# A change to a kernel

A Trainium2 kernel in raw Bass. Each change is traced through the code before it is run; then its result is given, and at the end why.

## The inputs

From the reference program:

~~~python
kernel_name = 'mk_prb_d1_jaxref_r4_d96c4e'
~~~

The reference program's inputs, by name, type and shape:

~~~text
L0_attn_x: float32 [8, 512, 256]
L0_attn_Wg: float32 [256, 256]
L0_attn_bg: float32 [256]
L0_attn_Wv: float32 [256, 256]
L0_attn_bv: float32 [256]
L0_attn_Wd: float32 [256, 256]
L0_attn_bd: float32 [256]
L0_ffn_Wg: float32 [8, 256]
L0_ffn_bg: float32 [8]
L0_ffn_bias: float32 [8]
L0_ffn_W1: float32 [8, 1024, 256]
L0_ffn_b1: float32 [8, 1024]
L0_ffn_W2: float32 [8, 256, 1024]
L0_ffn_b2: float32 [8, 256]
L0_ffn_Ws1: float32 [1024, 256]
L0_ffn_bs1: float32 [1024]
L0_ffn_Ws2: float32 [256, 1024]
L0_ffn_bs2: float32 [256]
~~~

## The kernel

This version passes the check below. Parts that the changes do not touch are left out, as marked.

~~~python
from contextlib import ExitStack, contextmanager
import concourse.bass as bass
from concourse import mybir
F32, F16, I32, U32 = mybir.dt.float32, mybir.dt.float16, mybir.dt.int32, mybir.dt.uint32
ALU, ACT, AX = mybir.AluOpType, mybir.ActivationFunctionType, mybir.AxisListType
P = 128
SEQS, SEQ, D, H, E = 8, 512, 256, 1024, 8
TOKENS = SEQS * SEQ
TPB = SEQ // P
KD, KH = D // P, H // P
ROWS, MID, LOW = 256, 128, 64
NA, NB, NC = 28, 8, 7
SLOTS = NA + NB + NC
FIRST = NA // 2
SIZES = (ROWS,) * FIRST + (MID,) + (ROWS, LOW, ROWS, MID) * (NC - 1) + (ROWS, ROWS, LOW, MID)
DEEP = 4
LIST = E * TOKENS + 4 * ROWS
NW = E + 1
HALF = KD * H
WSET = 4 * HALF
GATES = 3 * D
GCOL = GATES + E
XSCALE = 256.0
TOP = 2.0 ** 14
EXPONENT = 0x7F800000
SMALLEST = float(48 << 23)
EPS = 1e-5
SATURATED = 17.5
RING = 4
AHEAD = 3
PROJ = 6
WIDE = 2
WARM = 24
EVENTS = PROJ + KH
EV_A, H_A, S_A = SEQS * EVENTS, SEQS * KH, 2 * SEQS
UNITS = {ROWS: KH, MID: KH // 2, LOW: KH // 2}
COLUMN = {ROWS: 0, MID: NA, LOW: NA + NB}
assert [SIZES.count(r) for r in (ROWS, MID, LOW)] == [NA, NB, NC]
PER = 45
NPAR = 12
SPREAD = {None: (10, 11, 13, 14, 16, 18, 20), SEQS - 2: (9, 10, 11, 12, 13, 14, 15), SEQS - 1: (3, 4, 5, 5, 6, 7, 8)}
FIXED = NA - 1
TAIL = SLOTS - FIXED
FREE = -(-(TOKENS - (E - 1) * (ROWS - 1)) // ROWS)
class Slot:
    def __init__(self, n, c, rows, kth, unit, got, added):
        self.n, self.c, self.rows, self.kth, self.unit = n, c % DEEP, rows, kth, unit
        self.got, self.added = got, added
        self.column = kth + COLUMN[rows]
        self.u, self.units = c % 2, UNITS[rows]
        self.tiles, self.parts = max(rows // P, 1), min(rows, P)
def ahead(n, c):
    return Slot(n, c, ROWS, n, n * KH, (n - c % DEEP) * 8 + 32, (n - c % 2) * 16 + 32)
def order(n):
    if not 0 <= n < SLOTS:
        return None
    past = SIZES[:n]
    dmas = [16 * max(r // P, 1) for r in SIZES[:n + 1]]
    return Slot(n, n, SIZES[n], past.count(SIZES[n]), sum(UNITS[r] for r in past), sum(dmas[n % DEEP::DEEP]),
                sum(dmas[n % 2::2]))
def shares(s):
    return s.u if not isinstance(s.n, int) or s.n < FIRST else s.kth % 2 if s.rows == ROWS else 2 + (s.rows == LOW)
def preceding(s):
    return next((order(n) for n in range(s.n - 1, -1, -1) if shares(order(n)) == shares(s)), None)
class Tally:
    def __init__(self, eng, sem):
        self.eng, self.sem, self.base, self.k = eng, sem, 0, 0
    def mark(self, ins):
        ins.then_inc(self.sem, 1)
        self.k += 1
    def settle(self):
        self.eng.wait_ge(self.sem, self.base + self.k)
    @contextmanager
    def loop(self, trips, per):
        start = self.k
        assert not self.base
        with self.eng.Fori(0, trips) as i:
            self.base, self.k = i * per + start, 0
            yield i
            assert self.k == per, self.k
        self.base, self.k = 0, start + trips * per
def layer(nc, x, w1, w2, gates, b1, b2, gbias, sbias, out):
    ctx = ExitStack()
    with ctx:
        def sb(name, shape, dt):
            return ctx.enter_context(nc.sbuf_tensor(name, shape, dt))
        def sem(name):
            return ctx.enter_context(nc.semaphore(name))
        xhl_dram = nc.dram_tensor("xhl_rows", (TOKENS + ROWS, 2 * D), F16, kind="Internal").ap()
        list_dram = nc.dram_tensor("lists", (LIST, 2), U32, kind="Internal").ap()
        W = sb("W", [P, NW * WSET], F16)
        PT = sb("PT", [P, NW, NPAR], F32)
# ... lines 93 to 96 left out
        arena = sb("arena", [P, 7680], F32)
# ... lines 98 to 102 left out
        before = sb("before", [P, P], F16)
# ... lines 104 to 117 left out
        hhl = [arena[:, 1024 + i * ROWS:1024 + (i + 1) * ROWS].bitcast(F16).rearrange(
            "p (s n) -> p s n", s=2) for i in range(RING)]
        h32w = [arena[:, i * SEQ:(i + 1) * SEQ] for i in range(WIDE)]
        hhlw = [arena[:, 1024 + i * SEQ:1024 + (i + 1) * SEQ].bitcast(F16).rearrange("p (s n) -> p s n", s=2)
                for i in range(WIDE)]
        xt = [arena[:, 2048 + i * 1024:3072 + i * 1024] for i in range(2)]
        acc = arena[:, 4096:5120]
# ... lines 125 to 164 left out
        one = small[:, 192:200]
        top_z = small[:, 200:208].rearrange("p (k t) -> p k t", k=2)
        top_t = small[:, 208:216]
        best = small[:, 216:220]
        place_f = small[:, 220:228]
        scratch_a, scratch_p = small[:, 228:229], small[:, 230:232]
        shift = rt[:, 524:528]
        def table(a, b):
            return rt[:, a:b].rearrange("p (t e) -> p t e", e=E)
        z, eq, key, z2, pos, desc = (table(i * 32, i * 32 + 32) for i in range(6))
        oh = rt[:, 192:256].rearrange("p (k t e) -> p k t e", k=2, e=E)
        ohp = rt[:, 256:320].rearrange("p (k t e) -> p k t e", k=2, e=E)
        mask = rt[:, 320:336].bitcast(F16)
        starts, starts_i = rt[:, 340:340 + SLOTS], rt[:, 384:384 + SLOTS].bitcast(I32)
        addr, sets = rt[:, 384:384 + SLOTS], rt[:, 428:428 + SLOTS]
        ended = arena[:, 2048:2048 + FIXED * E].rearrange("p (i e) -> p i e", e=E)
        moved = arena[:, 2560:2560 + FIXED * E].rearrange("p (i e) -> p i e", e=E)
        late_ended, late_moved = (rt[:, i * TAIL * E:(i + 1) * TAIL * E].rearrange("p (i e) -> p i e", e=E)
                                  for i in range(2))
        mid_ended, mid_moved = (a.rearrange("p (i e) -> p i e", e=NB + 1) for a in (rt[:, 256:337], late[:, 0:81]))
        low_ended, low_moved = (late[:, 81 + i * NC * E:81 + (i + 1) * NC * E].rearrange("p (i e) -> p i e", e=E)
                                for i in range(2))
        bank = [ctx.enter_context(nc.psum_tensor(f"bank{i}", [P, 512], F32)) for i in range(8)]
        ps_e = bank[0:4]
        ps_y = bank[4:6]
        ps_t = bank[6]
        ps_t16 = ps_t[:, :].bitcast(F16)
        ps_low16 = [ps_e[i][:, :].bitcast(F16) for i in (3, 1)]
        ps_l = bank[7]
        x_in = [sem(f"x_in{i}") for i in range(2)]
        w_in = [[sem(f"w_in{l}{part}") for part in range(2)] for l in range(2)]
        gate_in, tab_in, bs2_in = sem("gate_in"), sem("tab_in"), sem("bs2_in")
        xhi_half, ghi_half, set_ok = sem("xhi_half"), sem("ghi_half"), sem("set_ok")
        const_ok = sem("const_ok")
        spare_ok = sem("spare_ok")
        spare_out = sem("spare_out")
        stage_used = [[sem(f"stage_used{l}{part}") for part in range(2)] for l in range(2)]
        gw_ok = sem("gw_ok")
        ssq_ok, norm_ok, scale_ok, whi_ok = sem("ssq_ok"), sem("norm_ok"), sem("scale_ok"), sem("whi_ok")
        var_ok, rs_ok, xs_ok, xhi_ok, xhl_ok = (sem(n) for n in ("var_ok", "rs_ok", "xs_ok", "xhi_ok", "xhl_ok"))
        b1_ok, iota_ok, bias_half = sem("b1_ok"), sem("iota_ok"), sem("bias_half")
        xhl_out = sem("xhl_out")
        xT_ps, xT_ok = sem("xT_ps"), sem("xT_ok")
        logit_ps, top_ok, tanh_ok, mask_ok, rank_ps = (
            sem(n) for n in ("logit_ps", "top_ok", "tanh_ok", "mask_ok", "rank_ps"))
        place_ok, entry_ok = sem("place_ok"), sem("entry_ok")
        list_out = [sem(f"list_out{i}") for i in range(2)]
        ev_ps, ev_act = sem("ev_ps"), sem("ev_act")
        hhl_ok, y_ps, y_ok = sem("hhl_ok"), sem("y_ps"), sem("y_ok")
        dec_ok = sem("dec_ok")
        scan_ok, scanT_ps, r_ok = sem("scan_ok"), sem("scanT_ps"), sem("r_ok")
        o_out = sem("o_out")
        route_ok = sem("route_ok")
        rows_list_in = [sem(f"rows_list_in{i}") for i in range(DEEP)]
        adds_list_in = [sem(f"adds_list_in{i}") for i in range(DEEP)]
        b2_in = [sem(f"b2_in{i}") for i in range(DEEP)]
        rows_in = [sem(f"rows_in{i}") for i in range(DEEP)]
        low_w1_in, low_w2_in, mid_w1_in = (sem(n) for n in ("low_w1_in", "low_w2_in", "mid_w1_in"))
        yT_ok, yT_ps, add_ok = sem("yT_ok"), sem("yT_ps"), sem("add_ok")
        rowsT_ps, rowsT_ok = sem("rowsT_ps"), sem("rowsT_ok")
        par_in = [sem(f"par_in{i}") for i in range(DEEP)]
        add_out = [sem(f"add_out{i}") for i in range(2)]
        dve_own, pool_own = sem("dve_own"), sem("pool_own")
        block = ctx.enter_context(nc.Block())
        x_v = x.rearrange("(b t p) d -> b p t d", t=TPB, p=P)
        xhl_v = xhl_dram[0:TOKENS].rearrange("(b t p) d -> b p t d", t=TPB, p=P)
        out_v = out[0:TOKENS].rearrange("(b t p) d -> b p t d", t=TPB, p=P)
        w1_v = w1.rearrange("e (c p) h -> e p c h", p=P)
        w2_v = w2.rearrange("e (j p) d -> e p j d", p=P)
        def chunks(ap, n):
            return ap.rearrange("p (t n) -> p t n", t=n)
        @block.sync
        def _(sp):
            def load_x(b):
                sp.dma_start(chunks(xt[b % 2], TPB), x_v[b]).then_inc(x_in[b % 2], 16)
            def load_w(layer_, part, n):
                c = (KD, KH)[layer_] // 2
                sp.dma_start(chunks(stage[layer_][:, part * HALF // 2:(part + 1) * HALF // 2], c),
                             (w1_v, w2_v)[layer_][n][:, part * c:(part + 1) * c, :]).then_inc(w_in[layer_][part], 16)
            load_x(0)
            sp.dma_start(chunks(graw, KD), gates.rearrange("(c p) n -> p c n", p=P)).then_inc(gate_in, 16)
            for l in range(2):
                for part in range(2):
                    load_w(l, part, 0)
            sp.dma_start(PT[:, :, 4:NPAR], b1).then_inc(tab_in, 16)
            sp.dma_start(gb, gbias[0].partition_broadcast(P)).then_inc(tab_in, 16)
            sp.dma_start(gb2, gbias[1].partition_broadcast(P)).then_inc(tab_in, 16)
# ... lines 252 to 261 left out
            def store_xhl(b):
                sp.wait_ge(xhl_ok, b + 1)
                sp.dma_start(xhl_v[b], xhl).then_inc(xhl_out, 16)
            def store_base(b):
                sp.wait_ge(y_ok, 2 * b + 2 + 2)
                sp.dma_start(out_v[b], chunks(acc, TPB)).then_inc(o_out, 16)
            def next_weights(n, l, part):
                sp.wait_ge(stage_used[l][part], n)
                load_w(l, part, n)
# ... lines 271 to 273 left out
            for b in range(SEQS):
# ... lines 275 to 286 left out
                if b == SEQS - 1:
# ... lines 288 to 292 left out
                    def set_of(s):
                        return sp.value_load(slot_set[0:1, bass.ds(s.column, 1)], min_val=0, max_val=NW - 1)
                    def load_list(s, to, landed, a=None):
                        if a is None:
                            a = sp.value_load(slot_at[0:1, bass.ds(s.column, 1)], min_val=0, max_val=LIST - s.rows)
                        sp.dma_start(to[s.c][0:s.parts, 0:s.tiles, :], list_dram[bass.ds(a, s.rows), :].rearrange(
                            "(p t) c -> p t c", t=s.tiles)).then_inc(landed[s.c], 16)
                    def set_values(s):
                        w = set_of(s)
                        sp.dma_start(par[s.c][:, :].unsqueeze(1), PT[:, bass.ds(w, 1), :]).then_inc(par_in[s.c], 16)
                        sp.dma_start(b2rows[s.c][:, :].unsqueeze(1), b2[bass.ds(w, 1), :].partition_broadcast(
                            P)).then_inc(b2_in[s.c], 16)
# ... lines 305 to 312 left out
            def rows_list(s, s4):
                sp.wait_ge(rows_in[s.c], s.got)
                load_list(s4, slot_rows, rows_list_in)
            def values_of(s, s2):
                if s.n < 2:
                    sp.wait_ge(o_out, 16 * SEQS)
                else:
                    sp.wait_ge(y_ok, s.n + S_A + 1)
                if s2.n == FREE:
                    sp.wait_ge(set_ok, NW)
                set_values(s2)
            def adds_list(s, s2):
                if s.n >= 2:
                    sp.wait_ge(add_out[s.u], s.added - 16 * s.tiles)
                load_list(s2, slot_adds, adds_list_in)
            def low_weights(s, l, used):
                if s.kth == 0:
                    for part in range(2):
                        sp.wait_ge(stage_used[l][part], NW)
                else:
                    sp.wait_ge(y_ps, used.unit + used.units + H_A + RING)
                sp.dma_start((low_w1, low_w2)[l], W[:, bass.ds(set_of(s) * WSET + l * 2 * HALF, 2 * HALF)]).then_inc(
                    (low_w1_in, low_w2_in)[l], 16)
            def mid_weights(s, used):
                if s.kth == 0:
                    sp.wait_ge(r_ok, 2 * SEQS)
                else:
                    sp.wait_ge(ev_ps, used.unit + used.units + EV_A)
                sp.dma_start(mid_w1, W[:, bass.ds(set_of(s) * WSET, 2 * HALF)]).then_inc(mid_w1_in, 16)
# ... lines 342 to 373 left out
        def _(pool):
            own = Tally(pool, pool_own)
            def made(ins):
                own.mark(ins)
            made(pool.memset(neghalf, -0.5))
# ... lines 379 to 390 left out
            def rstd(b):
                pool.wait_ge(var_ok, b + 1)
                made(pool.tensor_tensor(out=rs, in0=ve, in1=neghalf, op=ALU.pow))
                own.settle()
                pool.tensor_tensor(out=shift, in0=shift, in1=rs, op=ALU.mult).then_inc(rs_ok, 1)
            def fill_entries(b):
                u = b % 2
                if b >= 2:
                    pool.wait_ge(list_out[u], b // 2 * 2 * TPB * 16)
                for k in range(2):
                    v = entry[u][:, :].rearrange("p (k t c) -> p k t c", k=2, c=2)[:, k, :, 0]
                    pool.tensor_copy(v, token[:, b * TPB:(b + 1) * TPB]).then_inc(entry_ok, 1)
            def scatter(b, c):
                u = b % 2
                if c == 0:
                    pool.wait_ge(entry_ok, 2 * b + 2)
                    pool.wait_ge(place_ok, b + 1)
                else:
                    pool.wait_ge(ev_act, RING + b * EVENTS + SPREAD.get(b, SPREAD[None])[c - 1])
                pool.indirect_dma_start(
                    list_dram, bass.IndirectOffsetOnAxis(ap=place[u][:, c:c + 1], axis=0),
                    entry[u][:, 2 * c:2 * c + 2], None).then_inc(list_out[u], 16)
# ... lines 413 to 421 left out
            made(pool.iota(item_at_i[:, 1:NB + 1], pattern=[[MID, NB]], base=0, channel_multiplier=0))
            made(pool.iota(item_at_i[:, NB + 1:TAIL], pattern=[[LOW, NC]], base=0, channel_multiplier=0))
            own.settle()
            pool.nop().then_inc(iota_ok, 1)
# ... lines 426 to 440 left out
            def gather(s):
# ... lines 442 to 446 left out
                for t in range(s.tiles):
                    if s.n in (2, 3):
                        pool.wait_ge(ev_act, RING + EV_A + order(0).unit + 2 * (2 * s.n + t) - 7)
                    if s.rows == ROWS and s.n - DEEP >= FIRST + 1:
                        between = order(s.n - DEEP + 1)
                        pool.wait_ge(ev_act, RING + EV_A + between.unit + (4 if t else 1))
                    pool.indirect_dma_start(
                        xg[s.c][0:s.parts, t, :], None, xhl_dram,
                        bass.IndirectOffsetOnAxis(ap=slot_rows[s.c][0:s.parts, t, 0:1], axis=0)).then_inc(rows_in[s.c], 16)
            def scatter_add(s):
                if s.n:
                    pool.wait_ge(add_out[1 - s.u], order(s.n - 1).added)
                for t in range(s.tiles):
                    if t < s.tiles - 1:
                        pool.wait_ge(add_ok, s.kth + 1)
                    else:
                        pool.wait_ge(y_ok, S_A + s.n + 1 + 2)
                    pool.indirect_dma_start(
                        out, bass.IndirectOffsetOnAxis(ap=slot_adds[s.c][0:s.parts, t, 0:1], axis=0),
                        y_sb[shares(s)][0:s.parts, t * D:(t + 1) * D], None, compute_op=ALU.add).then_inc(add_out[s.u], 16)
# ... lines 467 to 477 left out
        def _(act):
            A = nc.scalar.activation
            def squares(n, l, part):
                act.wait_ge(w_in[l][part], n * 16 + 16)
                if (l, part) == (0, 0):
                    act.wait_ge(norm_ok, n + 1)
                o = n * WSET + l * 2 * HALF + part * HALF // 2
                ins = A(W[:, bass.ds(o, HALF // 2)], stage[l][:, part * HALF // 2:(part + 1) * HALF // 2],
                        ACT.Square, accum_out=ssq[:, 2 * l + part:2 * l + part + 1])
                if (l, part) == (1, 1):
                    ins.then_inc(ssq_ok, 1)
            def high_part(n, l, part):
                if (l, part) == (0, 0):
                    act.wait_ge(scale_ok, n + 2)
                    A(scratch_a, half[:, 0:1], ACT.Copy)
                o = n * WSET + l * 2 * HALF + part * HALF // 2
                ins = A(W[:, bass.ds(o, HALF // 2)], stage[l][:, part * HALF // 2:(part + 1) * HALF // 2],
                        ACT.Copy, scale=scl[:, l:l + 1])
                ins.then_inc(whi_ok, 1)
            def x_high(b):
                act.wait_ge(xs_ok, b)
                A(xhl[:, :, 0:D], chunks(xs, TPB), ACT.Copy).then_inc(xhi_ok, 1)
            def x_T(b, u, i):
                act.wait_ge(xT_ps, b * 2 + i + 1)
                A(xT[u][:, 2 * i:2 * i + 2, :], chunks(ps_t16, 2), ACT.Copy).then_inc(xT_ok, 1)
            def score(b):
                act.wait_ge(top_ok, b + 1)
                A(top_t, small[:, 200:208], ACT.Tanh, scale=0.5).then_inc(tanh_ok, 1)
            def projection(b, u, i):
                ch, g = divmod(i, 3)
                act.wait_ge(ev_ps, b * EVENTS + i + 1)
                if g == 0:
                    act.wait_ge(scanT_ps, b * 2 + 2)
                if i == 5:
                    act.wait_ge(scan_ok, b * 2 + 1)
                A((sg[ch], tv[ch], dec)[g], ps_e[(2 * u + i) % RING][:, :], ACT.Tanh,
                  bias=sbt[:, 2 * g + ch:2 * g + ch + 1], scale=(a_half, a_gate, a_half)[g]).then_inc(ev_act, 1)
            def gelu_wide(b, u, i):
                act.wait_ge(ev_ps, b * EVENTS + PROJ + i + 1)
                act.wait_ge(hhl_ok, b * KH + i + 1 + RING - WIDE)
                A(h32w[i % WIDE], ps_e[(2 * u + PROJ + i) % RING][:, :], ACT.Gelu, bias=PT[:, 0, 4 + i:5 + i],
                  scale=PT[:, 0, 0:1]).then_inc(ev_act, 1)
            def gelu(s, i, first=False):
                act.wait_ge(ev_ps, s.unit + i + EV_A + 1)
                act.wait_ge(hhl_ok, H_A + RING if first and i < RING else s.unit + i + H_A + 1)
                k, p, e = i % RING, par[s.c], KH // s.units
                r = s.rows if e > 1 else ROWS
                for jj in range(e):
                    c = slice(jj * r, (jj + 1) * r)
                    ins = A(h32[k][:, c], ps_e[k][:, c], ACT.Gelu, bias=p[:, 4 + e * i + jj:5 + e * i + jj],
                            scale=p[:, 0:1])
                ins.then_inc(ev_act, 1)
            def rows_T(s):
                act.wait_ge(rowsT_ps, s.n + 1)
                A(xgT_flat[s.u][:, 0:4 * s.rows], ps_t16[:, 0:4 * s.rows], ACT.Copy).then_inc(rowsT_ok, 1)
            def decay(b, ch):
                act.wait_ge(ev_act, RING + b * EVENTS + 3 * ch + 3)
                A(dec, dec, ACT.Identity, bias=half[:, 0:1], scale=0.499).then_inc(dec_ok, 1)
            def normed(b, u):
                act.wait_ge(rs_ok, b + 1)
                act.wait_ge(xhl_ok, b)
                for t in range(TPB):
                    ins = A(xs[:, t * D:(t + 1) * D], xt[u][:, t * D:(t + 1) * D], ACT.Identity, bias=shift[:, t:t + 1],
                            scale=rs[:, t:t + 1])
                ins.then_inc(xs_ok, 1)
            def opening():
                for i in range(2):
                    projection(0, 0, i)
                for part in range(2):
                    high_part(0, 0, part)
                projection(0, 0, 2)
                decay(0, 0)
                projection(0, 0, 3)
                projection(0, 0, 4)
                high_part(0, 1, 0)
                projection(0, 0, 5)
                act.wait_ge(spare_out, 64)
                act.wait_ge(set_ok, 1)
                gelu_wide(0, 0, 0)
                high_part(0, 1, 1)
                gelu_wide(0, 0, 1)
                decay(0, 1)
                score(0)
                gelu_wide(0, 0, 2)
                gelu_wide(0, 0, 3)
                normed(1, 1)
                gelu_wide(0, 0, 4)
                act.wait_ge(xhl_out, 16)
                x_high(1)
                for i in range(5, KH):
                    gelu_wide(0, 0, i)
                x_T(1, 1, 0)
            def sequence(b, u, last_=False):
                for i in range(PROJ):
                    projection(b, u, i)
                    if i in (2, 5):
                        decay(b, i // 3)
                    if i == 1:
                        if last_:
                            score(b)
                        squares(b, 0, 0)
                    if i == 4:
                        if not last_:
                            score(b)
                        squares(b, 0, 1)
                if last_:
                    act.wait_ge(xhl_out, 16 * SEQS)
                for i in range(KH):
                    gelu_wide(b, u, i)
                    if i in ((1, 2) if last_ else (0, 1)):
                        squares(b, 1, i - last_)
                    if i == 1 and not last_:
                        normed(b + 1, 1 - u)
                    if i == 2 and not last_:
                        act.wait_ge(xhl_out, b * 16 + 16)
                        x_high(b + 1)
                    if 0 <= i - 3 < 4:
                        high_part(b, (i - 3) // 2, (i - 3) % 2)
                if last_:
                    rows_T(order(0))
                else:
                    for i in range(2):
                        x_T(b + 1, 1 - u, i)
            nc.scalar.preload_act_table(ACT.Gelu)
            act.nop().then_inc(ev_act, RING)
            act.wait_ge(gate_in, 16)
            for part in range(2):
# ... lines 605 to 608 left out
            for t in range(TPB):
                A(xhl[:, t, 0:D], xt[0][:, t * D:(t + 1) * D], ACT.Identity, bias=shift[:, t:t + 1],
                  scale=rs[:, t:t + 1]).then_inc(xhi_half if t < TPB - 1 else xhi_ok, 1)
            act.wait_ge(scale_ok, 1)
            A(gw[:, 0, :, 0:D], chunks(graw, KD)[:, :, 0:D], ACT.Copy, scale=scl[:, 0:1]).then_inc(ghi_half, 1)
            x_T(0, 0, 0)
            A(gw[:, 0, :, D:GCOL], chunks(graw, KD)[:, :, D:GCOL], ACT.Copy, scale=scl[:, 0:1]).then_inc(whi_ok, 1)
            for part in range(4):
                squares(0, part // 2, part % 2)
# ... lines 618 to 623 left out
            def slot(s, turn1=None, turn2=None, first=False, part_of=None):
                act.wait_ge(par_in[s.c], (s.n - s.c) * 4 + 16)
                for j in range(KH):
                    gelu(s, j, first)
                    if part_of is not None and j in (1, 3, 5, 6):
                        part_of(NW - 1, *{1: (0, 0), 3: (0, 1), 5: (1, 0), 6: (1, 1)}[j])
                    if j == 4 and turn1 is not None:
                        rows_T(turn1)
                if turn2 is not None:
                    rows_T(turn2)
            def small_slot(s, turn2=None):
                act.wait_ge(par_in[s.c], (s.n - s.c) * 4 + 16)
                for k in range(s.units):
                    gelu(s, k)
                if turn2 is not None:
                    rows_T(turn2)
# ... lines 640 to 649 left out
        def _(dve):
            own = Tally(dve, dve_own)
            V = nc.vector
            def seq(ins):
                own.mark(ins)
                own.settle()
            def scales(n):
# ... lines 657 to 666 left out
                if n is None:
                    own.mark(V.tensor_scalar(a_gate, root[:, 0:1], 2.0 ** 63 / (TOP * XSCALE), None, ALU.mult))
                    own.mark(V.tensor_scalar(a_half, root[:, 0:1], 2.0 ** 62 / (TOP * XSCALE), None, ALU.mult))
                    return
                set_ = PT[:, bass.ds(n, 1), :].squeeze(1)
                seq(V.tensor_scalar(bound, root[:, 0:1], 2.0 ** 68, b1red[:, bass.ds(n, 1)], ALU.mult, ALU.add))
                own.mark(V.tensor_scalar(set_[:, 0:1], root[:, 0:1], 2.0 ** 63 / (TOP * XSCALE), None, ALU.mult))
# ... lines 674 to 679 left out
            def low_part(n, l, part):
                dve.wait_ge(whi_ok, n * 4 + 2 + 2 * l + part)
                o = n * WSET + l * 2 * HALF + part * HALF // 2
                ins = V.scalar_tensor_tensor(out=W[:, bass.ds(o + HALF, HALF // 2)],
                                             in0=stage[l][:, part * HALF // 2:(part + 1) * HALF // 2],
                                             scalar=scl[:, l:l + 1], in1=W[:, bass.ds(o, HALF // 2)], op0=ALU.mult,
                                             op1=ALU.subtract)
                ins.then_inc(stage_used[l][part], 1)
            def variances(b, u):
                dve.wait_ge(x_in[u], (b - u) * 8 + 16)
                for t in range(TPB):
                    own.mark(V.bn_stats(stats[:, t, :], xt[u][:, t * D:(t + 1) * D]))
                own.settle()
                V.memset(scratch, 0.0)
                for t in range(TPB):
                    own.mark(V.bn_aggr(mv[:, t, :], stats[:, t, :]))
                own.settle()
                own.mark(V.tensor_scalar(shift.unsqueeze(2), mv[:, :, 0:1], -1.0, None, ALU.mult))
                V.tensor_scalar(ve.unsqueeze(2), mv[:, :, 1:2], EPS, XSCALE ** -2, ALU.add,
                                ALU.mult).then_inc(var_ok, 1)
            def first_x():
                dve.wait_ge(rs_ok, 1)
                for t in range(TPB):
                    own.mark(V.tensor_scalar(xs[:, t * D:(t + 1) * D], xt[0][:, t * D:(t + 1) * D], rs[:, t:t + 1],
                                             shift[:, t:t + 1], ALU.mult, ALU.add))
            def first_low():
                for i, made in enumerate((xhi_half, xhi_ok)):
                    t = slice(2 * i, 2 * i + 2)
                    dve.wait_ge(made, 2 - i)
                    ins = V.tensor_tensor(xhl[:, t, D:2 * D], chunks(xs, TPB)[:, t, :], xhl[:, t, 0:D], ALU.subtract)
                ins.then_inc(xhl_ok, 1)
            def low_turned(b, u):
                dve.wait_ge(xT_ps, 2 * b + 2)
                V.tensor_copy(xT[u][:, 2:4, :], chunks(ps_low16[b], 2)).then_inc(xT_ok, 1)
            def gate_low(cols, made):
                dve.wait_ge(made, 1)
                V.scalar_tensor_tensor(out=gw[:, 1, :, cols], in0=chunks(graw, KD)[:, :, cols], scalar=scl[:, 0:1],
                                       in1=gw[:, 0, :, cols], op0=ALU.mult, op1=ALU.subtract).then_inc(gw_ok, 1)
            def x_low(b):
                dve.wait_ge(xhi_ok, b + 1)
                V.tensor_tensor(xhl[:, :, D:2 * D], chunks(xs, TPB), xhl[:, :, 0:D],
                                ALU.subtract).then_inc(xhl_ok, 1)
            def scan_input(b, ch):
                dve.wait_ge(ev_act, b * EVENTS + 3 * ch + 2 + RING)
                own.mark(V.scalar_tensor_tensor(out=sg[ch], in0=sg[ch], scalar=1.0, in1=tv[ch], op0=ALU.add,
                                                op1=ALU.mult))
            def scan(b, ch):
                own.settle()
                dve.wait_ge(dec_ok, b * 2 + ch + 1)
                V.tensor_tensor_scan(tv[ch], dec, sg[ch], 0.0, ALU.mult, ALU.add).then_inc(scan_ok, 1)
            def residual(b, u, i):
                dve.wait_ge(scanT_ps, b * 2 + i + 1 + 2)
                c = slice(i * 512, (i + 1) * 512)
                V.scalar_tensor_tensor(out=acc[:, c], in0=ps_t[:, :], scalar=0.5, in1=xt[u][:, c], op0=ALU.mult,
                                       op1=ALU.add).then_inc(r_ok, 1)
            def shared_result(b, i):
                dve.wait_ge(y_ps, (b + 1) * KH + RING)
                c = slice(i * 512, (i + 1) * 512)
                V.scalar_tensor_tensor(out=acc[:, c], in0=ps_y[i][:, :], scalar=PT[:, 0, 2:3], in1=acc[:, c],
                                       op0=ALU.mult, op1=ALU.add).then_inc(y_ok, 1)
            def best_two(b, part):
# ... lines 741 to 752 left out
                    seq(V.tensor_tensor(eq, src, top_z[:, k, :].unsqueeze(2).to_broadcast([P, TPB, E]),
                                        ALU.is_equal))
                    seq(V.tensor_tensor(key, eq, desc, ALU.mult))
                else:
                    k = part // 2 - 1
                    seq(V.tensor_reduce(best, key, AX.X, ALU.max))
                    seq(V.tensor_tensor(oh[:, k], key, best.unsqueeze(2).to_broadcast([P, TPB, E]), ALU.is_equal))
                    if k == 0:
                        seq(V.scalar_tensor_tensor(out=z2, in0=oh[:, 0], scalar=-1e30, in1=z, op0=ALU.mult,
                                                   op1=ALU.add))
                    else:
                        V.tensor_tensor(mask.rearrange("p (t e) -> p t e", e=E), oh[:, 0], oh[:, 1],
                                        ALU.add).then_inc(top_ok, 1)
            def places(b, u):
                dve.wait_ge(rank_ps, b + 1)
                ranks = ps_l[:, 64:96].rearrange("p (t e) -> p t e", e=E)
                seq(V.tensor_tensor(pos, ranks, carry.unsqueeze(1).to_broadcast([P, TPB, E]), ALU.add))
                own.mark(V.tensor_tensor(carry, carry, ps_l[:, 96:104], ALU.add))
                seq(V.tensor_tensor(ohp, oh, pos.unsqueeze(1).to_broadcast([P, 2, TPB, E]), ALU.mult))
                seq(V.tensor_reduce(place_f, ohp, AX.X, ALU.add))
                dve.wait_ge(entry_ok, b * 2 + 2)
                own.mark(V.tensor_copy(place[u][:, :], place_f))
                dve.wait_ge(tanh_ok, b + 1)
                v = entry[u][:, :].bitcast(F32).rearrange("p (n c) -> p n c", c=2)[:, :, 1:2]
                V.tensor_scalar(v, top_t.unsqueeze(2), 0.5, 0.5, ALU.mult, ALU.add).then_inc(place_ok, 1)
            def split(v, hi, lo, p):
                seq(V.tensor_scalar(hi, v, p[:, 1:2], None, ALU.mult))
                V.scalar_tensor_tensor(out=lo, in0=v, scalar=p[:, 1:2], in1=hi, op0=ALU.mult,
                                       op1=ALU.subtract).then_inc(hhl_ok, 1)
            def split_wide(b, i):
                dve.wait_ge(ev_act, b * EVENTS + PROJ + i + 1 + RING)
                dve.wait_ge(y_ps, b * KH + i + 1 + RING - WIDE)
                split(h32w[i % WIDE], hhlw[i % WIDE][:, 0, :], hhlw[i % WIDE][:, 1, :], PT[:, 0, :])
            def split_h(s, i, first=False):
                dve.wait_ge(ev_act, s.unit + i + EV_A + 1 + RING)
                dve.wait_ge(y_ps, H_A + RING if first and i < RING else s.unit + i + H_A + 1)
                k, c = i % RING, slice(0, s.rows * KH // s.units)
                split(h32[k][:, c], hhl[k][:, 0, c], hhl[k][:, 1, c], par[s.c])
            def opening():
                for part in range(4):
                    best_two(0, part)
                scales(0)
                scan_input(0, 0)
                for part in range(2):
                    low_part(0, 0, part)
                scan(0, 0)
                best_two(0, 4)
                low_part(0, 1, 0)
                split_wide(0, 0)
                low_part(0, 1, 1)
                split_wide(0, 1)
                variances(1, 1)
                split_wide(0, 2)
                scan_input(0, 1)
                scan(0, 1)
                split_wide(0, 3)
                places(0, 0)
                split_wide(0, 4)
                dve.wait_ge(bs2_in, 16)
                own.mark(V.tensor_scalar(bs2[:, :], bs2[:, :], 0.5, None, ALU.mult))
                residual(0, 0, 0)
                split_wide(0, 5)
                x_low(1)
                residual(0, 0, 1)
                split_wide(0, 6)
                split_wide(0, 7)
                low_turned(1, 1)
                dve.wait_ge(iota_ok, 1)
                own.mark(V.tensor_copy(starts, starts_i))
                own.mark(V.tensor_copy(item_at, item_at_i))
            def sequence(b, u, last_=False):
                if last_:
                    for part in range(5):
                        best_two(b, part)
                for part in range(2):
                    if not isinstance(b, int) or b > 1:
                        low_part(b - 1, 1, part)
                    if last_ and part == 0:
                        places(b, u)
                if not last_:
                    shared_result(b - 1, 0)
                    shared_result(b - 1, 1)
                    for part in range(5):
                        best_two(b, part)
                scan_input(b, 0)
                scan(b, 0)
                if last_:
                    shared_result(b - 1, 0)
                    shared_result(b - 1, 1)
                scan_input(b, 1)
                if not last_:
                    variances(b + 1, 1 - u)
                for i in range(KH):
                    split_wide(b, i)
                    if i == 0:
                        if not last_:
                            places(b, u)
                        scan(b, 1)
                    if last_ and i in (0, 1):
                        tables(i)
                    if i == (2 if last_ else 1):
                        scales(b)
                    if i == 2:
                        if not last_:
                            x_low(b + 1)
                        dve.wait_ge(o_out, b * 16)
                    if i in (2, 3):
                        residual(b, u, i - 2)
                    if i == 4 and not last_:
                        low_part(b, 0, 0)
                    if last_ and i >= 4:
                        low_part(b, (i - 4) // 2, (i - 4) % 2)
                if not last_:
                    low_part(b, 0, 1)
            def tables(part):
                if part == 0:
                    own.settle()
                    seq(V.tensor_tensor(count, carry, ebase, ALU.subtract))
                    seq(V.tensor_scalar(count_i, count, float(LOW - 1), None, ALU.add))
                    seq(V.tensor_scalar(pad_i, count_i, -LOW, None, ALU.bitwise_and))
# ... lines 873 to 889 left out
            def late_tables(part):
# ... lines 891 to 904 left out
                elif part == 2:
                    own.mark(V.memset(step_mid, 0.0))
                    own.mark(V.memset(step_low, 0.0))
                    seq(V.tensor_scalar(starts[:, NA:SLOTS], starts[:, NA:SLOTS], mid_end[:, E:E + 1], None,
                                        ALU.subtract))
                    seq(V.tensor_scalar(starts[:, NA + NB:SLOTS], starts[:, NA + NB:SLOTS], low_end[:, E - 1:E], None,
                                        ALU.subtract))
                elif part == 3:
                    own.mark(V.tensor_copy(step_mid[:, E - 1:E], ones_e[:, E - 1:E]))
# ... lines 914 to 957 left out
            V.engine_nop().then_inc(y_ok, 2)
            V.engine_nop().then_inc(hhl_ok, RING)
            for e in range(E):
                own.mark(V.memset(desc[:, :, e], float(E - e)))
# ... lines 962 to 975 left out
            dve.wait_ge(tab_in, 64)
            V.tensor_reduce(b1max, PT[:, :, 4:NPAR], AX.X, ALU.max, apply_absolute_value=True).then_inc(b1_ok, 1)
            own.mark(V.tensor_tensor(gb, gb, gb2, ALU.add))
            own.mark(V.tensor_scalar(sbt[:, 0:2], sbt[:, 0:2], 0.5, None, ALU.mult))
# ... lines 980 to 991 left out
            def turn(s):
                dve.wait_ge(y_ps, s.unit + s.units + H_A + RING)
                V.tensor_scalar(yT, ps_y[s.u][:, 0:KD * LOW], par[s.c][:, 2:3], None, ALU.mult).then_inc(yT_ok, 1)
            def bias_rows(s):
# ... lines 996 to 1012 left out
            def result(s):
                if s.rows == LOW:
                    dve.wait_ge(yT_ps, s.kth + 1)
                else:
                    dve.wait_ge(y_ps, s.unit + s.units + H_A + RING)
                own.settle()
                for t in range(s.tiles):
# ... lines 1020 to 1041 left out
            def small_slot(s, back):
                for k in range(s.units):
                    split_h(s, k)
                    if k == 0 and back.rows == LOW:
                        turn(back)
                    if k == 1:
                        result(back)
                    if k == 3:
                        bias_rows(s)
# ... lines 1051 to 1066 left out
        def _(pe):
            T = nc.tensor
            PASSES = ((0, 0), (0, 1), (1, 0))
            def x_transposes(b, i, to=ps_t16):
                for q in range(2):
                    for t in range(TPB):
                        c = (2 * i + q) * P
                        ins = T.transpose(to[:, q * SEQ + t * P:q * SEQ + (t + 1) * P], xhl[:, t, c:c + P],
                                          ident[:, :])
                ins.then_inc(xT_ps, 1)
            def norm_sum(n, sums):
                pe.wait_ge(ssq_ok, n + 2)
                T.matmul(sums, onesf[:, :], ssq, start=True, stop=True).then_inc(norm_ok, 1)
            def logits(b, u, first):
                pe.wait_ge(xT_ok, b * 2 + 2)
                if not first:
                    pe.wait_ge(place_ok, b)
                    pe.wait_ge(scale_ok, b + 1)
                for t in range(TPB):
                    for n in range(2 * KD):
                        c, xp = n // 2, n % 2
                        ins = T.matmul(ps_l[:, 2 * t * E:(2 * t + 2 - xp) * E], xT[u][:, 2 * xp + c, t * P:(t + 1) * P],
                                       gw[:, 0:2 - xp, c, GATES:GCOL], start=n == 0, stop=n == 2 * KD - 1,
                                       skip_group_check=True)
                ins.then_inc(logit_ps, 1)
            def ranks(b):
                pe.wait_ge(top_ok, b + 1)
                for v in range(TPB + 1):
                    n = min(TPB + 1 - v, TPB) * E
                    ins = T.matmul(ps_l[:, 64 + v * E:64 + v * E + n], (ones if v else before)[:, :],
                                   mask[:, 0:n], start=v == 0, stop=v == TPB, skip_group_check=True)
                ins.then_inc(rank_ps, 1)
            def scan_transposes(b, i):
                for t in range(2 * i, 2 * i + 2):
                    for ch in range(KD):
                        o = (t % 2) * D + ch * P
                        ins = T.transpose(ps_t[:, o:o + P], tv[ch][:, t * P:(t + 1) * P], identf[:, :])
                ins.then_inc(scanT_ps, 1)
            def projection(b, u, i):
                ch, g = divmod(i, 3)
                pe.wait_ge(ev_act, b * EVENTS + i + 1)
                for n in range(3 * KD):
                    c, (xp, wp) = n // 3, PASSES[n % 3]
                    o = g * D + ch * P
                    ins = T.matmul(ps_e[(2 * u + i) % RING][:, :], gw[:, wp, c, o:o + P], xT[u][:, 2 * xp + c, :],
                                   start=n == 0, stop=n == 3 * KD - 1)
                ins.then_inc(ev_ps, 1)
            def weights(w, o, n):
                return W[:, o:o + n] if w is None else W[:, bass.ds(w + o, n)]
            def layer1(ev, bank_, rhs, j, w):
                pe.wait_ge(ev_act, ev + 1)
                for n in range(3 * KD):
                    c, (wp, xp) = n // 3, PASSES[n % 3]
                    ins = T.matmul(bank_, weights(w, wp * HALF + c * H + j * P, P), rhs[:, 2 * xp + c, :],
                                   start=n == 0, stop=n == 3 * KD - 1)
                ins.then_inc(ev_ps, 1)
            def layer2(h, banks, j, w):
                for t in range(2 * len(banks)):
                    for hp, wp in PASSES:
                        ins = T.matmul(banks[t // 2][:, (t % 2) * D:(t % 2 + 1) * D], h[:, hp, t * P:(t + 1) * P],
                                       weights(w, (2 + wp) * HALF + j * D, D),
                                       start=(j, t % 2, hp, wp) == (0, 0, 0, 0), stop=(j, hp, wp) == (KH - 1, 1, 0),
                                       skip_group_check=True)
                ins.then_inc(y_ps, 1)
            def make(b, u, k):
                if k < PROJ:
                    projection(b, u, k)
                else:
                    layer1(b * EVENTS + k, ps_e[(2 * u + k) % RING][:, :], xT[u], k - PROJ, None)
            def first_layer(s, i, w):
# ... lines 1137 to 1142 left out
                if i == 0:
                    pe.wait_ge(landed, s.kth * 16 + 16)
                pe.wait_ge(ev_act, s.unit + i + EV_A + 1)
                for jj in range(2):
                    for n in range(3 * KD):
# ... lines 1148 to 1152 left out
            def second_layer(s, j, w):
                pe.wait_ge(hhl_ok, s.unit + j + H_A + 1 + RING)
                if j == 0:
                    pe.wait_ge(y_ok, s.n + S_A + 1)
# ... lines 1157 to 1161 left out
                for c in range(KD if s.rows == LOW else 1):
                    for jj in range(2):
                        for hp, wp in PASSES:
# ... lines 1165 to 1170 left out
                            ins = T.matmul(to, left, right, start=(j, c, jj, hp, wp) == (0, 0, 0, 0, 0),
                                           stop=(j, jj, hp, wp) == (s.units - 1, 1, 1, 0), skip_group_check=True)
                ins.then_inc(y_ps, 1)
            def turn_back(s):
                pe.wait_ge(yT_ok, s.kth + 1)
                for c in range(KD):
                    ins = T.transpose(ps_l[0:LOW, c * P:(c + 1) * P], yT[:, c * LOW:(c + 1) * LOW], identf[:, :])
                ins.then_inc(yT_ps, 1)
            def row_transposes(s):
                pe.wait_ge(rows_in[s.c], s.got)
                pe.wait_ge(rowsT_ok, s.n)
                r = s.parts
                for q in range(4):
                    for t in range(s.tiles):
                        o = (q * s.tiles + t) * r
                        ins = T.transpose(ps_t16[:, o:o + r], xg[s.c][0:r, t, q * P:(q + 1) * P], ident[0:r, 0:r])
                ins.then_inc(rowsT_ps, 1)
            def weight_set(s):
                w = pe.value_load(slot_set[0:1, bass.ds(s.column, 1)], min_val=0, max_val=NW - 1)
                return pe.snap(w * WSET)
            def sequence(b, u, first=False, last_=False):
# ... lines 1192 to 1208 left out
                for i in range(KH):
# ... lines 1210 to 1218 left out
                    if first and i % 4 == 0:
                        pe.wait_ge(stage_used[1][i // 4], 1)
                    pe.wait_ge(hhl_ok, b * KH + i + 1 + RING)
                    layer2(hhlw[i % WIDE], ps_y, i, None)
                    if i == last_ and not first:
# ... lines 1224 to 1231 left out
                    if first and i == 6:
                        pe.wait_ge(xhl_ok, 2)
                        pe.wait_ge(r_ok, 2)
                        x_transposes(1, 0)
                        pe.wait_ge(ev_act, RING + EVENTS)
                        x_transposes(1, 1, ps_low16[1])
                    if i == 4 and not first and not last_:
# ... lines 1239 to 1252 left out
            pe.nop().then_inc(scanT_ps, 2)
            pe.nop().then_inc(y_ps, RING)
            pe.wait_ge(const_ok, 5)
            for i in range(4 * WARM - 8):
# ... lines 1257 to 1312 left out
def kernel(**inputs):
# ... lines 1314 to 1330 left out
    aps = [nc.dram_tensor(k, v.shape, mybir.dt.from_np(v.dtype), kind="ExternalInput").ap() for k, v in arrays.items()]
    out = nc.dram_tensor("out", (TOKENS + ROWS, D), F32, kind="ExternalOutput").ap()
# ... lines 1333 to 1336 left out
~~~

## The check

Each version is built for the chip and then run in the instruction-level simulator with its race detector on. The run must end, and the outputs must be finite and agree with the reference within bounds. A version can fail by a data race, a semaphore race, a deadlock, NaN or inf, wrong values, a read of memory that it has not written, or a refusal by the build. The simulator fills memory that was never written with NaN and refuses most reads of bytes that still belong to an earlier tile.

## Change 1, to the kernel above

~~~diff
--- before.py
+++ after.py
@@ -195,6 +195,7 @@
         w_in = [[sem(f"w_in{l}{part}") for part in range(2)] for l in range(2)]
         gate_in, tab_in, bs2_in = sem("gate_in"), sem("tab_in"), sem("bs2_in")
         xhi_half, ghi_half, set_ok = sem("xhi_half"), sem("ghi_half"), sem("set_ok")
+        hhi_ok = sem("hhi_ok")
         const_ok = sem("const_ok")
         spare_ok = sem("spare_ok")
         spare_out = sem("spare_out")
@@ -540,6 +541,9 @@
                     ins = A(xs[:, t * D:(t + 1) * D], xt[u][:, t * D:(t + 1) * D], ACT.Identity, bias=shift[:, t:t + 1],
                             scale=rs[:, t:t + 1])
                 ins.then_inc(xs_ok, 1)
+            def high_half(i):
+                act.wait_ge(y_ps, i + 1 + RING - WIDE)
+                A(hhlw[i % WIDE][:, 0, :], h32w[i % WIDE], ACT.Copy, scale=PT[:, 0, 1:2]).then_inc(hhi_ok, 1)
             def opening():
                 for i in range(2):
                     projection(0, 0, i)
@@ -560,12 +564,14 @@
                 score(0)
                 gelu_wide(0, 0, 2)
                 gelu_wide(0, 0, 3)
+                high_half(3)
                 normed(1, 1)
                 gelu_wide(0, 0, 4)
                 act.wait_ge(xhl_out, 16)
                 x_high(1)
                 for i in range(5, KH):
                     gelu_wide(0, 0, i)
+                    high_half(i)
                 x_T(1, 1, 0)
             def sequence(b, u, last_=False):
                 for i in range(PROJ):
@@ -783,6 +789,10 @@
                 dve.wait_ge(ev_act, b * EVENTS + PROJ + i + 1 + RING)
                 dve.wait_ge(y_ps, b * KH + i + 1 + RING - WIDE)
                 split(h32w[i % WIDE], hhlw[i % WIDE][:, 0, :], hhlw[i % WIDE][:, 1, :], PT[:, 0, :])
+            def low_half(i, made):
+                dve.wait_ge(hhi_ok, made)
+                V.scalar_tensor_tensor(out=hhlw[i % WIDE][:, 1, :], in0=h32w[i % WIDE], scalar=PT[:, 0, 1:2],
+                                       in1=hhlw[i % WIDE][:, 0, :], op0=ALU.mult, op1=ALU.subtract).then_inc(hhl_ok, 1)
             def split_h(s, i, first=False):
                 dve.wait_ge(ev_act, s.unit + i + EV_A + 1 + RING)
                 dve.wait_ge(y_ps, H_A + RING if first and i < RING else s.unit + i + H_A + 1)
@@ -805,17 +815,17 @@
                 split_wide(0, 2)
                 scan_input(0, 1)
                 scan(0, 1)
-                split_wide(0, 3)
+                low_half(3, 1)
                 places(0, 0)
                 split_wide(0, 4)
                 dve.wait_ge(bs2_in, 16)
                 own.mark(V.tensor_scalar(bs2[:, :], bs2[:, :], 0.5, None, ALU.mult))
                 residual(0, 0, 0)
-                split_wide(0, 5)
+                low_half(5, 2)
                 x_low(1)
                 residual(0, 0, 1)
-                split_wide(0, 6)
-                split_wide(0, 7)
+                low_half(6, 3)
+                low_half(7, 4)
                 low_turned(1, 1)
                 dve.wait_ge(iota_ok, 1)
                 own.mark(V.tensor_copy(starts, starts_i))
~~~

### Trace

1. The hunks, in order.
 - A new semaphore `hhi_ok`.
 - ACT gets `high_half(i)`. It waits on `y_ps`, reads `h32w[i % WIDE]` and `PT[:, 0, 1:2]`, writes `hhlw[i % WIDE][:, 0, :]` and increments `hhi_ok`.
 - The ACT `opening` calls `high_half(3)` after `gelu_wide(0, 0, 3)`, and `high_half(i)` right after `gelu_wide(0, 0, i)` for i = 5, 6, 7.
 - DVE gets `low_half(i, made)`. It waits on `hhi_ok`, reads `h32w` and `hhlw[..][:, 0, :]`, writes `hhlw[..][:, 1, :]` and increments `hhl_ok`.
 - The DVE `opening` replaces `split_wide` for i = 3, 5, 6, 7 by `low_half(3, 1)`, `(5, 2)`, `(6, 3)`, `(7, 4)`. The waits on `ev_act` and `y_ps`, and the settle inside `split`, go with them.

2. Semaphore counts of the new pair. The ACT calls come in the order 3, 5, 6, 7, so `hhi_ok` reads 1, 2, 3, 4. The DVE waits ask 1, 2, 3, 4 for the same indices. There is one incrementing engine and no clear. `hhl_ok` still gets one increment per i from DVE, in the order 0 to 7, so its totals do not change.

3. Can ACT overwrite `hhlw` while PE still reads it? `high_half(3)` waits for `y_ps` >= 3+1+4-2 = 6. The start value is 4, from `pe.nop().then_inc(y_ps, RING)`, so layer2 of i = 0 and 1 is done. Buffer 3 % 2 = 1 was last read by layer2(1). For i = 5 the wait is 8, so layer2(3) is done; for 6 it is 9, so layer2(4); for 7 it is 10, so layer2(5). Each is the last reader of that buffer. DVE's write of the low half follows `hhi_ok`, which follows the same wait. The lost `y_ps` wait is therefore carried over through ACT.

4. Does a ring of waits arise? `high_half(3)` needs layer2(1), which needs `hhl_ok` from `split_wide(0, 1)`. That split depends on `gelu_wide(0, 0, 1)`, earlier on ACT. `high_half(5)` needs layer2(3), so `low_half(3, 1)`, so `high_half(3)` and, before it on DVE, `scan(0, 1)`. The latter needs `decay(0, 1)`, which ACT issues before `score(0)`. `high_half(6)` needs layer2(4) and `split_wide(0, 4)`, behind `places(0, 0)`. Its `tanh_ok` comes from `score(0)`, earlier. `high_half(7)` needs layer2(5) and `low_half(5, 2)`, with `residual(0, 0, 0)` behind `scanT_ps`. PE's x transposes for sequence 1 stand under `i == 6`, after layer2(6), and wait for `xhl_ok` 2. `x_low(1)` gets it from `x_high(1)`, issued before gelu 5. Their second wait, `RING + EVENTS` = 18 on `ev_act`, is met by gelu 7. Parts of PE's `sequence` are left out, but the printed lines show no ring.

5. Overwriting `h32w`. `gelu_wide(0, 0, 5)` writes buffer 1 after `hhl_ok` >= 5+1+4-2 = 8, that is, four halves done, including `low_half(3, 1)`, which itself follows `high_half(3)`. So both readers of buffer 1 are finished. For i = 7 the wait is 10, which includes `low_half(5, 2)`. This direction is ordered.

6. Is `PT[:, 0, 1:2]` written before ACT reads it? `opening` waits `set_ok` >= 1 before `gelu_wide(0, 0, 0)`. The tail of `scales` that writes column 1 and raises `set_ok` is left out; nothing printed shows a fault there. As operands, an SBUF [P, 1] scale and an fp16 SBUF output are legal for an ACT Copy; `gelu_wide` already passes a [P, 1] scale. The in0 fp32 and in1 fp16 of `low_half` are the same as in `split`.

7. Is `h32w` complete when `high_half` reads it? The writer is `A(h32w[i % WIDE], ..., ACT.Gelu, ...).then_inc(ev_act, 1)`, the reader `A(hhlw[i % WIDE][:, 0, :], h32w[i % WIDE], ACT.Copy, ...)`. Both are on ACT and adjacent, with only `act.wait_ge(y_ps, i + 1 + RING - WIDE)` between them. Completion of gelu 3 is `ev_act` = 4+6+3+1 = 14. `high_half(3)` does not wait for 14.

8. Can the `y_ps` wait stand in for it? `y_ps` = 6 comes from layer2(1). With `AHEAD = 3`, PE may by then have made event PROJ+4 = 10, whose own wait is `ev_act` >= 11, that is, events up to index 6 (gelu 0). Even that says nothing of gelu 3, index 9. For i = 7, `y_ps` = 10 comes from layer2(5), which needs h of 5 and not gelu 7. No chain from the gelu's completion back to the copy exists for 3, 5, 6 or 7.

9. Does issue order on ACT close it? The language rules say same-engine waits are often required because of deep pipelines. The Trainium skill's Vector engine page says a ScalarE accumulator output used as the next op's `scale` operand is read stale without a semaphore, and its ScalarE page has back-to-back ACTIVATEs overlapping by about 93 ns. Strict FIFO is an order of starting and not a guarantee of visible data. The kernel's own ACT code treats it so: `decay` waits `ev_act` for `RING + b * EVENTS + 3 * ch + 3`, the increment of its own engine's `projection` that wrote `dec`, and `x_high` waits `xs_ok`, raised by ACT's `normed`. The copy after the gelu has no counterpart of these waits.

10. Does DVE suffer the same? `low_half` waits on `hhi_ok`, attached to the copy, so the high half is there. The former `ev_act` wait that covered the gelu's result is gone, and what replaces it rests on ACT finishing in order. That is secondary to step 7.

11. Weighing. Buffer reuse, counts and progress close. The read of `h32w` in `high_half(3)` directly behind its gelu is unordered on every schedule, and repeats at 5, 6 and 7. A race detector should report it at the first pair, before any value comparison. The forecast is a data race on `h32w` within ACT.

Verdict before the run: it fails with a data race (chance of passing: 6 in 100).

### Result

The version failed with a data race.

~~~text
RaceCondition: Single-core race (core 0)
READ(arena) without proper synchronization with prior op WRITE(arena) which is Activation instruction #32, but this READ is only synchronized with Activation instructions through #28.
Prior Instruction I-3874 : ACT Activation wait:S[hhl_ok]>=6 out=[dt.float32@arena_set+512:[[7680, 128], [1, 512]]] in=[dt.float32@bank1_set:[[512, 128], [1, 512]], dt.float32@PT_set+7:[[108, 128], [1, 1]], dt.float32@PT_set:[[108, 128], [1, 1]], 0] func=ActivationFunctionType.Gelu  update:S[ev_act]++1
Current Instruction I-3876 : ACT Activation wait:S[y_ps]>=6 out=[dt.float16@arena_set+3072:[[15360, 128], [1, 512]]] in=[dt.float32@arena_set+512:[[7680, 128], [1, 512]], 0, dt.float32@PT_set+1:[[108, 128], [1, 1]], 0] func=ActivationFunctionType.Copy  update:S[hhi_ok]++1
~~~

## Trying a fix

Step 7 found it: I-3874 writes arena+512, which is `h32w[1]`, and I-3876 reads it holding only `y_ps` >= 6; Activation #32 lies beyond the synchronized #28. The copy needs its gelu's count, `RING + PROJ + i + 1`, and one line in `high_half` serves all four calls.

~~~diff
--- before.py
+++ after.py
@@ -543,4 +543,5 @@
                 ins.then_inc(xs_ok, 1)
             def high_half(i):
+                act.wait_ge(ev_act, RING + PROJ + i + 1)
                 act.wait_ge(y_ps, i + 1 + RING - WIDE)
                 A(hhlw[i % WIDE][:, 0, :], h32w[i % WIDE], ACT.Copy, scale=PT[:, 0, 1:2]).then_inc(hhi_ok, 1)
~~~

The waits become 14, 16, 17 and 18 for i = 3, 5, 6, 7, each raised by a gelu issued earlier on ACT, so they add no ring. `low_half` inherits the order through `hhi_ok`. The settles lost with `split` are a smaller risk: `shared_result` still follows `residual` through `hhl_ok` and `y_ps`. Remaining doubt lies in PE's left-out lines, in the left-out tail of `scales`, and in a fault the first stop hid. Chance of passing: 88 in 100.

The patched version passed the check.

The run confirms that the patched version passes in the simulator; it was not run on a chip. The added line cures the fault and orders no more than the read of `h32w` needs. It gives up only the overlap of each Copy with the gelu directly before it; the split between ACT and DVE stays whole.

## Why change 1 failed

The rule comes from the message and the code: a read must be ordered after the completion of the write, by a wait on it, by a chain of waits that follows it or by an explicit drain, even on the same engine. Before the change `split_wide` on DVE had it, as `dve.wait_ge(ev_act, b * EVENTS + PROJ + i + 1 + RING)`; the read moved to ACT without it.

Harm on a chip is unclear, since this version was not run on one. The Trainium skill's Vector engine page reports stale same-engine reads for a ScalarE accumulator output used as the next op's `scale`, and on DVE for the tail of a tile that the previous op wrote.

The trace in hindsight. Step 7 decided it, with step 8 ruling out `y_ps`.

One slip: step 4 calls the `RING + EVENTS` wait "Their second wait". It is the third, since `pe.wait_ge(r_ok, 2)` stands between it and the `xhl_ok` wait. `residual(0, 0, 1)` supplies that and comes before `low_half(6, 3)` on DVE, so no ring follows.

Steps 4 and 6 rest partly on left-out lines, and step 8's "may by then have made" on PE's unprinted order. The patched version, which keeps those waits and operands, settles the doubts of progress and operands in the simulator. Step 10's second concern is absent there, because the Copy now follows `ev_act`.

To carry over. When a read moves from another engine to the engine that wrote the buffer, check that the old wait on the writer's completion moves with it, or that another chain of waits or an explicit drain gives the same order; a wait for buffer reuse, such as `y_ps` here, does not cover the fresh write.
